# A change to a kernel

A Trainium2 kernel in raw Bass. Each change is traced through the code before it is run; then its result is given, and at the end why.

## The inputs

From the reference program:

~~~python
kernel_name = 'mk_pixart_seq_d1_seqx_r2_222b25'
~~~

The reference program's inputs, by name, type and shape:

~~~text
x: float32 [16, 256, 512]
cond_1024: float32 [16, 512]
ctx_1024: float32 [16, 256, 512]
L0_xcond_ln1_w: float32 [1024, 512]
L0_xcond_ln1_b: float32 [1024]
L0_xcond_ln2_w: float32 [1024, 512]
L0_xcond_ln2_b: float32 [1024]
L0_xcond_ln3_w: float32 [1024, 512]
L0_xcond_ln3_b: float32 [1024]
L0_xcond_qkv_w: float32 [1536, 512]
L0_xcond_sa_out_w: float32 [512, 512]
L0_xcond_q_w: float32 [512, 512]
L0_xcond_k_w: float32 [512, 512]
L0_xcond_v_w: float32 [512, 512]
L0_xcond_ca_out_w: float32 [512, 512]
L0_xcond_ffn_w1: float32 [2048, 512]
L0_xcond_ffn_b1: float32 [2048]
L0_xcond_ffn_w2: float32 [512, 2048]
L0_xcond_ffn_b2: float32 [512]
~~~

## The kernel

This version passes the check below. Parts that the changes do not touch are left out, as marked.

~~~python
from contextlib import ExitStack
import concourse.bass as bass
import numpy as np
from concourse import mybir
F32 = mybir.dt.float32
F32R = mybir.dt.float32r
ACT = mybir.ActivationFunctionType
ALU = mybir.AluOpType
AX = mybir.AxisListType
P = 128
EPS = 1e-5
ROPE_BASE = 10000.0
MATS = "qkvo"
KC = 4
T = 2
LAG = 13
WARM_START, WARM_X = 14, 14
LOW = 5
EARLY = 8
BY_ACT = 2
NE = 3
def stage_order(B):
    N = 2 * B
    places = {}
    def put(place, *step):
        places.setdefault(place, []).append(step)
    def weight_rows(place, rows, gap, lead):
        for n, row in enumerate(rows):
            put(place + gap * n - lead, "w_load", *row)
            put(place + gap * n, "w_high", *row)
            put(place + gap * n + LOW, "w_low", *row)
    def layer_rows(layer, m):
        return [(layer, m, c) for c in range(KC)]
    def spread(first, count, units):
        last = {}
        for n, unit in enumerate(units):
            place = first + n * count // len(units)
            put(place, *unit)
            last[unit[:4]] = place
        return last
    def project(m, i, t):
        return [("project", m, i, t, c) for c in range(KC)]
    def turns(last):
        for step, place in last.items():
            put(place + 5, "rope_high", *step[1:])
            put(place + 7, "rope_low", *step[1:])
            put(place + 7, "spill", *step[1:])
    def shares(*stretches):
        last = {}
        for first, count, units in stretches:
            last.update(spread(first, count, units))
        return last
    for i in range(-1, N):
        p, ahead = 48 * i, i + 2
        if 0 <= i < 4:
            n, h = 1 + i // 2, i % 2
            for c in range(KC):
                put(p + 20 if i == 0 else p - 14, "mod_load", n, h, c)
            for place, kind in ((30, "mod"), (31, "mod_copy"), (34, "mod_turn"), (35, "mod_add")):
                put(p + place, kind, n, h)
        if ahead < N + 2:
            late = {N: 26, N + 1: 14}.get(ahead, 0)
            steps = {2: (1, 3, 4, 8, 11), B + 1: (-3, 0, 1, 5, 8)}.get(ahead, (-13, -5, -4, 1, 5))
            for place, step in zip(steps, (("stats", ahead, 0), ("stats", ahead, 1), ("norm", ahead), ("scale", ahead, 0), ("scale", ahead, 1))):
                put(p + late + place, *step)
            x_place = p + late + (31 if ahead == B else 18 if B < ahead < N else 16)
            for half in range(2):
                put(x_place + 3 * half, "turn_x", ahead, half)
                put(x_place + 2 + 3 * half, "x_high", ahead, half)
                put(x_place + 4 + 3 * half, "x_low", ahead, half)
        if ahead < N:
            if ahead >= B:
                put(p - 10, "ctx_load", ahead)
                put(p + 9, "ctx_split", ahead)
            k, q, v = (project(m, ahead, 0) + project(m, ahead, 1) for m in "kqv")
            if ahead < B:
                turns(spread(p + 29, 13, k))
                spread(p + 66, 11, v)
            elif ahead == N - 1:
                turns(shares((p + 29, 7, k[:4]), (p + 60, 12, k[4:])))
                turns(shares((p + 46, 12, q[:4]), (p + 74, 10, q[4:])))
                shares((p + 96, 12, v[:4]), (p + 110, 14, v[4:]))
            else:
                turns(spread(p + 18, 11, k))
                spread(*((p + 42, 9, v) if ahead == B else (p + 42, 13, v)))
            if ahead < N - 1:
                turns(spread(*((p + 42, 13, q) if ahead < B else (p + 50, 10, q) if ahead == B else (p + 29, 13, q))))
        if i >= 1:
            put(p + 32, "res_load", i - 1)
            spread(p + 55, 9, [("project", "o", i - 1, t, c) for cs in (range(KC - 1), (KC - 1,)) for t in range(T) for c in cs])
            put(p + 66, "store", i - 1)
        if i == N - 1:
            put(p + 68, "res_load", i)
            for c in range(KC - 1):
                spread(p + (73, 81, 98)[c], 6, [("project", "o", i, t, c) for t in range(T)])
        if i == N - 1:
            for j, begins in enumerate(((28, 31, 34), (49, 56, 86))):
                for c in range(NE):
                    put(p + begins[c], "early", c, j)
        if i == B - 2:
            weight_rows(p + 6, layer_rows(1, "k"), 3, 8)
            weight_rows(p + 19, layer_rows(1, "q"), 3, 8)
            weight_rows(p + 28, layer_rows(1, "v"), 3, 8)
        if i == B:
            weight_rows(p + 66, layer_rows(1, "o"), 3, 8)
        if i == N - 2:
            weight_rows(p + 45, [("ffn", k, 0) for k in (0, 2, 4, 1, 3, 5, 6, 7)], 5, 15)
    for G in range(2 * N):
        for n, kind in ((24, "log"), (25, "max_split"), (30, "max_turn"), (31, "max_copy"), (32, "max_rows")):
            put(24 * G + n, kind, G)
    for quad in range(2, 4 * N):
        put(12 * quad - 20, "stack", "k", quad)
        put(12 * quad - 17, "stack", "q", quad)
    for G in range(2 * N):
        place = 3 * (8 * G + LAG + 8) + 2
        for n, kind in enumerate(("mix", "o_split", "o_low")):
            put(place + n, kind, G)
    rows = {m: layer_rows(0, m) for m in MATS}
    for c, row in enumerate(rows["o"]):
        put(4 * c + 4, "w_high", *row)
        put(4 * c + 4 + LOW, "w_low", *row)
    yield ("warm", WARM_START)
    yield ("ones",)
    for h in range(2):
        yield ("mod_load", 0, h, None)
        if h == 0:
            yield ("x_load", 0)
    for row in rows["k"]:
        yield ("w_load", *row)
    for row in rows["q"]:
        yield ("first_load", *row)
    for t in range(T):
        yield ("stats", 0, t)
    yield ("norm", 0)
    for t in range(T):
        yield ("scale", 0, t)
    def split(m, cs, after=None):
        for c in cs:
            yield ("w_high", *rows[m][c])
            yield ("w_low", *rows[m][c])
            if after:
                yield ("w_load", *rows[after][c])
    def rotated(m, t):
        for kind in ("rope_high", "rope_low", "spill"):
            yield (kind, m, 0, t)
    for h in range(2):
        yield ("mod", 0, h)
        yield ("mod_copy", 0, h)
        yield ("mod_turn", 0, h)
        yield ("mod_add", 0, h)
    yield from split("k", (0, 1))
    for half in range(2):
        yield ("turn_x", 0, half)
    for half in range(2):
        yield ("x_high", 0, half)
        yield ("x_low", 0, half)
    yield from split("k", (2, 3))
    yield ("warm", WARM_X)
    for row in rows["v"]:
        yield ("w_load", *row)
    yield from split("q", range(KC))
    early = [step for place in sorted(places) if place < -24 for step in places.pop(place)]
    turns_of_x = ("turn_x", "x_high", "x_low")
    yield from project("k", 0, 0)
    yield from (step for step in early if step[0] in ("stats", "norm"))
    yield from project("q", 0, 0)
    yield from (step for step in early if step[0] == "scale")
    yield from rotated("k", 0)
    yield from project("k", 0, 1)
    yield from rotated("q", 0)
    for quad in range(2):
        yield ("stack", "k", quad)
    yield from (step for step in early if step[0] in turns_of_x)
    yield from project("q", 0, 1)
    yield from rotated("k", 1)
    for quad in range(2):
        yield ("stack", "q", quad)
    yield from split("v", range(KC), "o")
    yield from rotated("q", 1)
    yield ("b1_load",)
    for place in sorted(place for place in places if place < 0):
        yield from places.pop(place)
    for t in range(T):
        yield from project("v", 0, t)
    HEADS = 16 * N
    for n in range(HEADS + LAG + 6):
        for part in range(3):
            if part == 0 and n < HEADS:
                yield ("scores", n)
            if part == 1 and n >= LAG and n - LAG < HEADS:
                yield ("weigh", n - LAG)
            if part == 2 and n < HEADS:
                yield ("total", n)
            for step in places.pop(3 * n + part, ()):
                yield step
    assert not places, places
    for t in range(T):
        yield ("project", "o", N - 1, t, KC - 1)
    yield ("store", N - 1)
def block_kernel(nc, x, condT, ctxT, lnT, lnb, attnT, w1T, b1, w2T, b2, cos, sin, pick, ident_in, x1, x2, out):
    B, L, D = x.shape
    H = 2 * pick.shape[1]
    HD = D // H
    HALF = HD // 2
    F = b1.shape[1] * P
    HG = H // 2
    FC = F // P
    ROWS = 3 * HD
    OH = 4
    MROWS = ROWS + 2
    N_ITEMS = 2 * B
    order = list(stage_order(B))
    kinds = {}
    nth = {}
    for step in order:
        kinds[step[0]] = kinds.get(step[0], 0) + 1
        nth[step] = kinds[step[0]]
    products, raw_turn = {}, {}
    for step in order:
        if step[0] == "project" and step[4] == KC - 1:
            products[step[1:4]] = len(products) + 1
    ropes = {}
    for m, i, t in products:
        if m in "qk":
            ropes[m, i, t] = len(ropes) + 1
    values, sums = {}, {}
    for m, i, t in products:
        if m == "v":
            values[i, t] = len(values) + 1
        if m == "o":
            sums[i, t] = len(sums) + 1
    NW = 4
    slot_loads, turn = [0] * NW, 0
    for step in order:
        if step[0] == "w_load":
            slot = turn % NW
            turn += 1
        elif step[0] == "mod_load" and step[1]:
            slot = step[3]
        else:
            continue
        slot_loads[slot] += 1
        raw_turn[step] = (slot, slot_loads[slot])
    raw_before, held = {}, {}
    for step in order:
        if step in raw_turn:
            slot = raw_turn[step][0]
            raw_before[step] = held.get(slot)
            held[slot] = step
    bank_users = []
    for step in order:
        if step[0] == "turn_x":
            bank_users.append(step)
        elif (step[0] == "project" and step[4] == 0) or step[0] in ("mod", "mod_turn", "early"):
            bank_users.append(step)
    bank_turn = {step: n for n, step in enumerate(bank_users)}
    NB = 3
    score_users = [step for step in order if step[0] in ("scores", "weigh", "max_turn", "mix")]
    score_turn = {step: n for n, step in enumerate(score_users)}
    NS = 5
    with ExitStack() as whole:
        turned = {m: nc.dram_tensor(f"{m}_turned", (2, D, 2, L), F32, kind="Internal").ap() for m in "qk"}
        def sem(name):
            return whole.enter_context(nc.semaphore(name))
        def keep(name, shape, dt=F32):
            return whole.enter_context(nc.sbuf_tensor(name, shape, dt))
        ident = keep("ident", [P, P])
        gb = keep("gb", [P, 3, 2 * KC, B])
        neg_half = keep("neg_half", [P, 4])
        w_hi, w_lo = (keep(f"w_{part}", [P, 4 * KC, D], F32R) for part in ("hi", "lo"))
        xx_hi, xx_lo = (keep(f"xx_{part}", [P, 2, KC, L], F32R) for part in ("hi", "lo"))
        res = keep("res", [P, T, D])
        b1_sb = keep("b1_sb", [P, F // P])
        x_out, b1_in = sem("x_out"), sem("b1_in")
        v_kept = [keep(f"v_kept{n}", [P, T, D]) for n in range(2)]
        def early_hidden(c):
            return v_kept[c // 2][:, c % 2, :]
        def hidden_row(k):
            c = k // 2
            if k % 2 == 0:
                return w1T[:, c * P:(c + 1) * P].rearrange("(k p) f -> p k f", p=P)
            return w2T[c * P:(c + 1) * P, :]
        def hidden_view(k, raw):
            return raw.rearrange("p (k f) -> p k f", k=KC) if k % 2 == 0 else raw
        w_split = sem("w_split")
        with ExitStack() as stage:
            def sb(name, shape, dt=F32):
                return stage.enter_context(nc.sbuf_tensor(name, shape, dt))
            w_raw = sb("w_raw", [P, NW, D])
            ln_b = sb("ln_b", [P, 3, 2 * KC])
            cond_sb = sb("cond_sb", [P, (KC + 1) * B])
            cos_sb = sb("cos_sb", [P, L])
            sin_sb = sb("sin_sb", [P, L])
            xn = sb("xn", [P, T, D])
            stats = sb("stats", [P, T, 6])
            mv = sb("mv", [P, T, 2])
            rstd_in = sb("rstd_in", [P, T])
            rstd = sb("rstd", [P, T])
            xT = sb("xT", [P, KC, L])
            (x_hi, ctx_hi), (x_lo, ctx_lo) = ([both[:, n, :, :] for n in range(2)] for both in (xx_hi, xx_lo))
            rope_c = [sb(f"rope_c{n}", [P, 2, L]) for n in range(2)]
            rope_s = sb("rope_s", [P, 2, L])
            NT = 2
            rot_hi, rot_lo = (sb(f"rot_{part}", [P, NT, 2, L], F32R) for part in ("hi", "lo"))
            NQ = 6
            qT = sb("qT", [MROWS, NQ, OH, L], F32R)
            kT = sb("kT", [MROWS, NQ, OH, L], F32R)
            NV = 3
# ... lines 309 to 315 left out
            NP = 9
# ... lines 317 to 319 left out
            def psum(name, n):
                return stage.enter_context(nc.psum_tensor(name, [P, n, 512], F32))
# ... lines 322 to 335 left out
            STACKS = {"q": 2, "k": 3}
# ... lines 337 to 353 left out
            def by_halves(w, row, m):
                if m not in ("q", "k"):
                    return w[:, row, :]
                return w[:, row, :].rearrange("p (s h d) -> p h s d", s=2, d=HALF)
            def bank(step):
                return bank_turn[step] % NB
# ... lines 360 to 378 left out
            def score_bank(step):
                return score_turn[step] % NS
            def scores_left(step):
                n = score_turn[step] - NS
                if n < 0:
                    return None
                old = score_users[n]
                return {"scores": total_done, "weigh": exp_done, "max_turn": maxes_copied, "mix": o_lo_done}[old[0]], nth[old]
            def sides(m, i):
                if m == "o":
                    return o_hi, o_lo
                if i < B and i % 2 == 0 or B <= i < N_ITEMS and m in "kv" or i == N_ITEMS + 1:
                    return ctx_hi, ctx_lo
                return x_hi, x_lo
            def x_users(i):
                before = i - 2 if i < B or i > N_ITEMS else i - 1
                readers = "qkv" if before < B else "q" if i <= N_ITEMS else "kv"
                return max(products[m, before, t] for m in readers for t in range(T))
            def raw_row(layer, m, c):
                if (layer, m) == (0, "q"):
                    return first_q[c], first_q_in[c], 16
                slot, loads = raw_turn["w_load", layer, m, c]
                return w_raw[:, slot, :], raw_in[slot], 16 * loads
            def raw_left(step):
                old = raw_before[step]
                if old is None:
                    return None
                if old[0] == "w_load":
                    return w_split, nth["w_low", *old[1:]]
                return mod_turned, nth["mod_turn", *old[1:3]]
            def x_ready(m, i, c):
                if m == "o":
                    return o_lo_done, 2 * i + c // 2 + 1
                half = c // 2
                if m in "kv" and i >= B:
                    return ctx_low_done, 2 * (i - B) + half + 1
                return x_low_done, nth["x_low", i, half]
            def last_use(m, layer, c):
                return nth["project", m, layer * B + B - 1, 1, c]
            def rot_free(n):
                m, i, t = list(ropes)[n - 1 - NT]
                return spilled[m][t], 32 * (i + 1)
            def attention_tensor(eng):
                for step in order:
# ... lines 423 to 503 left out
                    elif kind == "max_turn":
                        G = step[1]
# ... lines 506 to 510 left out
                    elif kind == "weigh":
                        n = step[1]
                        quad, j = divmod(n, OH)
                        if n % HG == 0:
                            G = n // HG
# ... lines 516 to 522 left out
                    elif kind == "mix":
                        G = step[1]
# ... lines 525 to 538 left out
            def attention_scalar(eng):
# ... lines 540 to 542 left out
                for step in order:
# ... lines 544 to 582 left out
                    elif kind == "x_high":
# ... lines 584 to 588 left out
                        eng.activation(sides("q", i)[0][:, ks, :], xT[:, ks, :], ACT.Copy).then_inc(x_hi_done, 1)
                    elif kind == "ctx_split":
                        i = step[1]
                        eng.wait_ge(ctx_in, 16 * (i - B + 1))
# ... lines 593 to 603 left out
                    elif kind == "max_copy":
                        G = step[1]
# ... lines 606 to 610 left out
                    elif kind == "max_rows":
                        G = step[1]
# ... lines 613 to 631 left out
                    elif kind == "log":
                        G = step[1]
# ... lines 634 to 644 left out
                    elif kind == "o_split":
                        G = step[1]
# ... lines 647 to 653 left out
            def attention_vector(eng):
# ... lines 655 to 657 left out
                for step in order:
# ... lines 659 to 746 left out
                    elif kind == "max_split":
                        G = step[1]
# ... lines 749 to 759 left out
                    elif kind == "o_low":
                        G = step[1]
# ... lines 762 to 780 left out
            def attention_gpsimd(eng):
                eng.wait_ge(constants_set, 1)
                for step in order:
# ... lines 784 to 790 left out
                    elif kind == "x_low":
# ... lines 792 to 795 left out
                        eng.tensor_tensor(lo[:, ks, :], xT[:, ks, :], hi[:, ks, :].bitcast(F32), ALU.subtract).then_inc(x_low_done, 1)
                    elif kind == "ctx_split":
                        i = step[1]
                        for half in range(2):
# ... lines 800 to 816 left out
            def attention_sync(eng):
                def load_x(i):
                    layer, b = divmod(i, B)
                    if i:
                        eng.wait_ge(x_turned, nth["turn_x", i - 1, 1])
                    if layer:
                        eng.wait_ge(x_out, 16 * (i - B + 1))
                    eng.dma_start(xn[:, :, :], (x, x1, x2)[layer][b].rearrange("(t p) d -> p t d", p=P)).then_inc(x_in, 16)
                eng.dma_start(cond_sb[:, 0:KC * B].rearrange("p (c b) -> p c b", b=B), condT.rearrange("(c p) b -> p c b", p=P)).then_inc(small_in["cond"], 16)
                for step in order:
# ... lines 827 to 846 left out
                    elif kind == "w_load":
# ... lines 848 to 853 left out
                        else:
                            eng.dma_start(w_raw[:, slot, :],
                                          attnT[layer, MATS.index(m), c * P:(c + 1) * P, :]).then_inc(raw_in[slot], 16)
                    elif kind == "ctx_load":
                        i = step[1]
                        eng.wait_ge(x_low_done, nth["x_low", i - 1, 1])
# ... lines 860 to 908 left out
        with ExitStack() as stage:
            def sb(name, shape, dt=F32):
                return stage.enter_context(nc.sbuf_tensor(name, shape, dt))
            U = 4 * P
            UT = U // P
            NU = B * L // U
            PER = U // L
            PAIRS = FC // 2
            W_PLACE = {1: 0, 2: 1, 4: 2, 5: 3, 6: 4, 7: 5, 3: 6}
            X_PLACE = {n: n - 1 for n in range(1, 8)}
            PRODUCTS = ((1, 2, 5, 6), (7,), (4, 3))
            BANK = {5: 1, 3: 1, 2: 2}
            OPENS = (1, 5, 2)
            X_ORDER = (1, 2, 3, 7, 5, 6, 4)
            NX = len(X_ORDER)
            WF = 2 * P
            cw_hi, cw_lo = ([sb(f"cw_{part}{n}", [P, 7 * WF], F32R) for n in range(2)] for part in ("hi", "lo"))
            s_sb = sb("s_sb", [P, 4, WF])
            NR = 4
# ... lines 928 to 938 left out
            def factors(part, kept):
                return [[kept[:, n // 2, 2 * (n % 2):2 * (n % 2) + 2, :] if s == 0 and n < 4 else sb(f"xf_{part}{s}{n}", [P, 2, L], F32R)
                         for n in range(7)] for s in range(2)]
            xf_hi, xf_lo = factors("hi", xx_hi), factors("lo", xx_lo)
            NH = 3
# ... lines 944 to 947 left out
            ps_y = stage.enter_context(nc.psum_tensor("ps_y", [P, UT, 512], F32))
            ps_h = stage.enter_context(nc.psum_tensor("ps_h", [P, 4, 512], F32))
# ... lines 950 to 959 left out
            def down_row(c):
                return 2 * c + 1 if 2 * c + 1 < EARLY else c + EARLY // 2 if c + EARLY // 2 < 4 * KC else 2 * (c + EARLY // 2 - 4 * KC)
            def up_place(c):
                n = c - EARLY // 2
                return divmod(n, 3) if n < 6 else (1, n - 6) if n < 9 else (0, n - 9)
            def up_row(c):
                if 2 * c < EARLY:
                    return w_hi[:, 2 * c, :], w_lo[:, 2 * c, :]
                buffer, n = up_place(c)
                cols = slice(n * D, (n + 1) * D)
                return cw_hi[buffer][:, cols], cw_lo[buffer][:, cols]
            def row_of(k):
                if k % 2 == 0:
                    return up_row(k // 2)
                return w_hi[:, down_row(k // 2), :], w_lo[:, down_row(k // 2), :]
            def factor_buffer(p):
                return (p + 1) % 2
            def pair_raw(p, n):
                return 2 * FC - EARLY + 2 * p + n
            def hidden_order():
                ahead = EARLY
                def next_x(u, first):
                    if u == NU:
                        return []
                    halves = [(j, half) for j in range(PER) for half in range(2)]
                    steps = [(place, ("norm", u, j)) for j, place in enumerate((2, 6))]
                    steps += [(place, ("scale", u, j)) for j, place in enumerate((3, 7))]
                    steps += [(place, ("turn", u, *jh)) for jh, place in zip(halves, (4, 5, 8, 9))]
                    steps += [(place, ("factor_low", u, n)) for n, place in enumerate((8, 9, 11, 12, 13, 14, 15))]
                    steps += [(place, ("factor", u, n)) for n, place in enumerate((6, 7, 10, 11, 12, 13, 14))]
                    if first == 0:
                        steps = [(place + (place < 10) - (step[0].startswith("factor") and step[2] == NX - 1), step) for place, step in steps]
                    return steps
# ... lines 993 to 995 left out
                for c in range(NE, FC):
                    if c == FC - 2:
                        yield ("weights", 0)
                    yield ("up", c)
                    while ahead < min(EARLY + 2 * (c - NE) + 4, 2 * FC):
                        yield ("split", ahead)
                        ahead += 1
                    for done in range(NE) if c == NE else (c - 1,) if c < FC - 1 else ():
                        yield ("down", 0, done)
# ... lines 1005 to 1030 left out
            def bank(p, n):
                return BANK[n] if n in BANK else 3 * (p % 2)
            def ups(p, n):
                return FC - NE + 7 * p + n
            def chunk_up(c):
                return c - NE + 1
            def gelus(a):
                if a < FC:
                    return a + 1
                p, n = divmod(a - FC, 2)
                return FC + 3 * p + 2 + n
            def downs(a):
                u, c = divmod(a, FC)
                if c == FC - 1:
                    return y_done, UT * (u + 1)
                return down_done, a + 1 - u
            def turned(u, j, half):
                return 2 * (PER * (u - 1) + j) + half + 1
            def hidden_tensor(eng):
                ahead = pairs_begun = 0
                for step in hidden:
                    if step[0] == "turn":
                        u, j, half = step[1:]
                        n = turned(u, j, half)
                        ahead = n
                        if n > 1:
                            eng.wait_ge(fx_full, n - 1)
# ... lines 1058 to 1078 left out
                    elif step[0] == "products":
# ... lines 1080 to 1088 left out
                        for n in PRODUCTS[part]:
                            if n == 2 and p:
                                eng.wait_ge(c_done, 3 * p - 2)
                            if n == 2 and ahead:
                                eng.wait_ge(fx_full, ahead)
                            if n == 5:
                                eng.wait_ge(*((c_done, 3 * p) if p else (gelu_done, FC)))
# ... lines 1096 to 1126 left out
            def weights_free(p):
                return ups(p - 2, 7) if p >= 2 else chunk_up(FC - 1) if p else chunk_up(FC - 4)
            def split_free(k):
                if k % 2 == 0:
                    c = k // 2
                    return max((chunk_up(old) for old in range(EARLY // 2, c) if up_place(old) == up_place(c)), default=0)
                row = down_row(k // 2)
                return chunk_up(row // 2) if NE <= row // 2 < EARLY // 2 else 0
            def hidden_scalar(eng):
                def round_hidden(a):
                    if a >= NH:
                        eng.wait_ge(*downs(a - NH))
                    eng.activation(h_hi[a % NH][:, :], h_sb[a % 2][:, :], ACT.Copy).then_inc(h_hi_done, 1)
                def copy_sum(p, n):
                    eng.wait_ge(up_done, ups(p, (1, 4, 5)[n]))
                    eng.activation(u_sb[n][:, :], ps_h[:, bank(p, 1), 0:L], ACT.Copy).then_inc(u_copied, 1)
                def second_chunk(p):
                    a = FC + 2 * p + 1
                    c = a % FC
                    eng.wait_ge(c_done, 3 * p + 3)
                    eng.activation(h_sb[1][:, :], h_sb[1][:, :], ACT.Gelu, bias=b1_sb[:, c:c + 1]).then_inc(gelu_done, 1)
                    eng.wait_ge(gelu_done, gelus(a))
                    round_hidden(a)
# ... lines 1150 to 1221 left out
            def factor_of(n):
                return (xb[0][0], xb[0][1], xb[1][1], t_sb, xb[1][0], t_sb, xb[0][1])[n]
            def factor_ready(u, n):
                if n < 3:
                    return fx_full, turned(u, *((0, 0), (0, 1), (1, 1))[n])
                return t_done, 4 * (u - 1) + n - 2
            def hidden_vector(eng):
                eng.memset(half_sb[:, :], -0.5).then_inc(half_set, 1)
                def rest_of_hidden(a):
                    eng.wait_ge(h_hi_done, a + 1)
                    eng.tensor_tensor(h_lo[a % NH][:, :], h_sb[a % 2][:, :], h_hi[a % NH][:, :].bitcast(F32),
                                      ALU.subtract).then_inc(h_lo_done, 1)
# ... lines 1234 to 1305 left out
                def residual(u, j):
                    eng.wait_ge(fres_in[j], 16 * (u + 1))
                    for t in range(j * T, (j + 1) * T):
                        eng.tensor_tensor(f_res[t], f_res[t], b2_sb[:, :], ALU.add).then_inc(b2_added, 1)
# ... lines 1310 to 1352 left out
                def load_residual(u):
                    if u in (0, NU - 1):
                        eng.wait_ge(x_out, 16 * N_ITEMS)
                    for j in range(PER):
                        into = res if j == 0 else f_more
                        if u == 0 and j:
                            eng.wait_ge(gelu_done, NE)
                        eng.dma_start(into[:, :, :], x2[u * PER + j].rearrange("(t p) d -> p t d", p=P)).then_inc(fres_in[j], 16)
                def load_x(u, j):
                    n = PER * (u - 1) + j
                    if n:
                        eng.wait_ge(fx_turned, 2 * n)
                    else:
                        eng.wait_ge(gelu_done, 2)
                    if u == NU - 1:
                        eng.wait_ge(x_out, 16 * N_ITEMS)
                    eng.dma_start(xn[:, :, :], x2[u * PER + j].rearrange("(t p) d -> p t d", p=P)).then_inc(fx_in, 16)
                def load_row(n):
                    k = n + EARLY if n < 2 * FC - EARLY else 2 * ((n - (2 * FC - EARLY)) % FC ^ 1)
                    if n >= NR:
                        old = n - NR
                        if old < 2 * FC - EARLY:
                            eng.wait_ge(f_split, old + 1)
                        else:
                            eng.wait_ge(cw_lo_done, 3 * ((old - (2 * FC - EARLY)) // 2 + 1))
                    eng.dma_start(hidden_view(k, raw[n % NR][:, :]), hidden_row(k)).then_inc(fraw_in[n % NR], 16)
# ... lines 1379 to 1416 left out
def rope_tables(length, half):
    inv_freq = (1.0 / np.float32(ROPE_BASE) ** (np.arange(half, dtype=np.float32) / np.float32(half))).astype(np.float32)
    ang = np.arange(length, dtype=np.float32)[None, :] * np.tile(inv_freq, P // half)[:, None]
    by = (2 * half) ** -0.25
    return (np.cos(ang) * by).astype(np.float32), (np.sin(ang) * by).astype(np.float32)
def kernel(x, cond_1024, ctx_1024, L0_xcond_ln1_w, L0_xcond_ln1_b, L0_xcond_ln2_w, L0_xcond_ln2_b,
# ... lines 1423 to 1427 left out
    B, L, D = a["x"].shape
# ... lines 1429 to 1435 left out
    arrays = {
# ... lines 1437 to 1448 left out
        "pick": np.tile(np.eye(D // (2 * half) // 2, dtype=np.float32), (2, 1)),
# ... lines 1450 to 1453 left out
    ins = [nc.dram_tensor(f"in_{n}", v.shape, mybir.dt.from_np(v.dtype), kind="ExternalInput").ap() for n, v in arrays.items()]
    x1, x2 = (nc.dram_tensor(n, (B, L, D), F32, kind="Internal").ap() for n in ("x_after_self", "x_after_cross"))
    out = nc.dram_tensor("out_y", (B, L, D), F32, kind="ExternalOutput").ap()
# ... lines 1457 to 1460 left out
~~~

## The check

Each version is built for the chip and then run in the instruction-level simulator with its race detector on. The run must end, and the outputs must be finite and agree with the reference within bounds. A version can fail by a data race, a semaphore race, a deadlock, NaN or inf, wrong values, a read of memory that it has not written, or a refusal by the build. The simulator fills memory that was never written with NaN and refuses most reads of bytes that still belong to an earlier tile.

## Change 1, to the kernel above

~~~diff
--- before.py
+++ after.py
@@ -60,6 +60,9 @@
                 put(p + place, kind, n, h)
         if ahead < N + 2:
             late = {N: 26, N + 1: 14}.get(ahead, 0)
+            held = {B: 24, B + 1: 18, B + 2: 12, B + 3: 6}.get(ahead, 0)
+            if ahead > B:
+                late += held
             steps = {2: (1, 3, 4, 8, 11), B + 1: (-3, 0, 1, 5, 8)}.get(ahead, (-13, -5, -4, 1, 5))
             for place, step in zip(steps, (("stats", ahead, 0), ("stats", ahead, 1), ("norm", ahead), ("scale", ahead, 0), ("scale", ahead, 1))):
                 put(p + late + place, *step)
@@ -70,8 +73,8 @@
                 put(x_place + 4 + 3 * half, "x_low", ahead, half)
         if ahead < N:
             if ahead >= B:
-                put(p - 10, "ctx_load", ahead)
-                put(p + 9, "ctx_split", ahead)
+                put(p - 10 + held, "ctx_load", ahead)
+                put(p + 9 + held, "ctx_split", ahead)
             k, q, v = (project(m, ahead, 0) + project(m, ahead, 1) for m in "kqv")
             if ahead < B:
                 turns(spread(p + 29, 13, k))
@@ -81,10 +84,10 @@
                 turns(shares((p + 46, 12, q[:4]), (p + 74, 10, q[4:])))
                 shares((p + 96, 12, v[:4]), (p + 110, 14, v[4:]))
             else:
-                turns(spread(p + 18, 11, k))
-                spread(*((p + 42, 9, v) if ahead == B else (p + 42, 13, v)))
+                turns(spread(p + 18 + held, 11, k))
+                spread(p + 42 + held, 9 if held else 13, v)
             if ahead < N - 1:
-                turns(spread(*((p + 42, 13, q) if ahead < B else (p + 50, 10, q) if ahead == B else (p + 29, 13, q))))
+                turns(spread(*((p + 42, 13, q) if ahead < B else (p + 29 + held, 13, q))))
         if i >= 1:
             put(p + 32, "res_load", i - 1)
             spread(p + 55, 9, [("project", "o", i - 1, t, c) for cs in (range(KC - 1), (KC - 1,)) for t in range(T) for c in cs])
@@ -98,9 +101,7 @@
                 for c in range(NE):
                     put(p + begins[c], "early", c, j)
         if i == B - 2:
-            weight_rows(p + 6, layer_rows(1, "k"), 3, 8)
-            weight_rows(p + 19, layer_rows(1, "q"), 3, 8)
-            weight_rows(p + 28, layer_rows(1, "v"), 3, 8)
+            weight_rows(p - 4, [row for m in "kqv" for row in layer_rows(1, m)], 5, 8)
         if i == B:
             weight_rows(p + 66, layer_rows(1, "o"), 3, 8)
         if i == N - 2:
~~~

### Trace

1. The hunks, in order.
 - Hunk 1: new `held` (24, 18, 12, 6 for items B to B+3). `late += held` only when `ahead > B`. It moves stats, norm, scale, `turn_x`, `x_high`, `x_low` (buffers `xn`, `xT`, `x_hi`, `x_lo`, the projection banks).
 - Hunk 2: `ctx_load` and `ctx_split` move by `held`, for item B as well (`ctx_hi`, `ctx_lo`, `ctx_in`, `ctx_low_done`).
 - Hunk 3: k and v of cross items move by `held`; v is spread over 9 places where held.
 - Hunk 4: q for cross items goes to `p + 29 + held`; item B gets 53 instead of 50.
 - Hunk 5: twelve layer-1 k, q, v rows in one train from `p - 4`, gap 5, lead 8 (`w_raw` slots, `w_hi`, `w_lo`, `w_split`).
 No shape or allocation changes. Every engine walks the one list `order`, so the new risk is a wait whose fulfilling step now lies later.

2. Size of B. `load_x` needs `x_out` at `16 * (i - B + 1)`. Item B needs the store of item 0, at place 48+66 = 114, before stats at 48(B-2)-13. B=4 gives 83, so B must be larger; B=8 fits, and `held` then never touches N or N+1. Places below are relative to p' = 48(B-2).

3. Weight train. Does a slot reload come before its split? Load n is at -12+5n, high at -4+5n, low at 1+5n. The same slot is loaded again at 8+5n, after low n. `raw_left` names `w_low` n, already earlier. First trip -12/-4/1, middle (n=5) 13/21/26, last (n=11) 43/51/56. The counts come from `slot_loads` and `nth`, rebuilt from the order. No inversion.

4. Are layer-0 rows overwritten before last use? Item B-1 has i = B-3. k projections end at -19 + 7*13//8 = -8, before -4. q runs from -6 to 5, before high at 16. v runs from 18 to 27, before high at 36. `last_use` therefore names earlier steps in all three.

5. Are layer-1 rows ready? k low ends at 16 and k(B) starts at 42. q low ends at 36 and q(B) starts at 53. v low ends at 56 and v(B) starts at 66. All in order.

6. Rotations and stacks. For item B, k ends at 51 and spills at 58; `stack k` is at 76. q ends at 64 and spills at 71; `stack q` is at 79. B+1: k 84 to 93, spill 100, stack 124; q 95 to 106, spill 113, stack 127. B+3 (base 144): q 179 to 190, spill 197, stack 223. These hold.

7. `x_hi` reuse through `x_users`. x_high(B) at 33 follows v(B-1) at 27. x_high(B+1) at 48+18+18+2 = 86 follows q(B) at 64. x_high(B+2) at 128 follows q(B+1) at 106. x_high(B+3) at 170 follows q(B+2) at 148. Producer before reader: x_low(B,1) at 38 against q 53; x_low(B+1,1) at 91 against 95; x_low(B+2,1) at 133 against 137. Closed.

8. `xn` reuse: `load_x` waits `x_turned` for turn_x(i-1,1). turn_x(B,1) at 34, stats(B+1) at 63; turn_x(B+1,1) at 87, stats(B+2) at 95; turn_x(B+2,1) at 129, stats(B+3) at 137. Closed.

9. `ctx_hi` reuse. split(B+1) at 75 against v(B) ending 73; split(B+2) at 117 against 115; split(B+3) at 159 against 157; split(B+4) at 201 against 199. Tight but ordered.

10. Where does raw context land? `ctx_load` carries `eng.wait_ge(x_low_done, nth["x_low", i - 1, 1])`. `x_low` reads `xT` and `x_hi`; waiting for the previous item's `x_low` protects `xT`, the one printed F32 staging tile of shape `[P, KC, L]` that fits `ctxT`. The DMA's destination line is left out, so this is an inference, but that wait has little other purpose. The cycle of `xT` is then: x_low(i-1), ctx_load(i), ctx_split(i), turn_x(i), x_high(i), x_low(i).

11. That cycle under the new places:
 - B+1: x_low(B,1) 38, load 56, split 75, turn_x 84.
 - B+2: 91, 98, 117, turn_x 126.
 - B+3: 133, 140, 159, turn_x 168.
 - B+4: 175, 182, 201, turn_x 210.
 - Item B: x_low(B-1,1) -25, load -10+24 = 14, split 9+24 = 33, but `x_place` is `p + late + 31` with late 0, so turn_x(B,0) is at 31.
 Only item B is inverted. Before the change split(B) stood at 9, well ahead of 31.

12. What follows at item B? At place 33 both x_high(B,0) (`x_place + 2`) and ctx_split(B) stand. Within one iteration the `x_high` put runs before the `ctx_split` put, so the list reads turn_x(B,0) 31, x_high(B,0) 33, ctx_split(B) 33, turn_x(B,1) 34.
 The copy of turn_x(B,0) into `xT` must be held until ctx_split(B) has read it. Could the k projections supply that order indirectly? For later cross items of the passing version, all but the last, turn_x and k both start at `p + 18` with turn_x put first, so k cannot order it and an explicit wait on the context split is needed.
 With that wait, the copying engine stands at turn_x(B,0) waiting for `ctx_low_done`. The scalar engine stands at x_high(B,0), whose `activation` reads `xT` and needs that copy. Its own `ctx_split` comes later, and its queue is strict FIFO, as the Trainium skill's page on the tensor engine states. GpSimd's half subtracts the high part which the scalar engine has not made. The three wait in a ring. If the scalar engine did the copy, it would wait on its own later step.

13. Could it be a race instead? If the copy had no wait on the split, turn_x(B,0) would overwrite `xT` while the context DMA lands or is still unread. The copy's waits are left out. The argument in step 12 favours an explicit wait, since a passing version under a race detector has to order those writes.

14. Ranking. Weight rows, projections, `x_hi`, `xn` and `ctx_hi` stay ordered. Item B's context split is behind its own `turn_x` and `x_high`: `held` delays the context but `if ahead > B` leaves x in place. The expected result is a deadlock at item B; a race on `xT` is the lesser possibility, and a pass needs context staging in some unseen buffer.

Verdict before the run: it deadlocks (chance of passing: 9 in 100).

### Result

The version deadlocked.

~~~text
DeadlockException: Deadlock detected!
simulate(): machine quiescent with 9 timeline(s) still parked — deadlock:
  Core 0: ACT waits for DVE, DVE waits for PL, PL waits for ACT.
  Core 0: ACT is stuck at I-14583 (EventSemaphore, just before kernel.py:590): x_full (Sem148) is 32 and must be >= 33. DVE I-18874 (TensorScalarPtr, kernel.py:779) would add 1, but comes 2 instructions after I-18872, where DVE is stuck; 35 more instructions would add to it.
  Core 0: DVE is stuck at I-18872 (EventSemaphore, just before kernel.py:779): ctx_low_done (Sem171) is 0 and must be >= 2. PL I-21352 (TensorTensor, kernel.py:803) would add 1, but PL is stuck at it; 31 more instructions would add to it.
  Core 0: PL is stuck at I-21352 (TensorTensor, kernel.py:803): ctx_hi_done (Sem150) is 0 and must be >= 1. ACT I-14587 (Activation, kernel.py:598) would add 1, but comes 3 instructions after I-14583, where ACT is stuck; 31 more instructions would add to it.
  Core 0: PE is stuck at I-5880 (EventSemaphore, just before kernel.py:521): total_done (Sem155) is 235 and must be >= 236. ACT I-14594 (Activation, kernel.py:630) would add 1, but comes 8 instructions after I-14583, where ACT is stuck; 276 more instructions would add to it.
  Core 0: SP is stuck at I-23068 (DMACopy, kernel.py:856): w_split (Sem102) is 22 and must be >= 23. DVE I-18876 (Tensor
~~~

## Trying a fix

Step 12 found this ring. ACT needs x_full 33 from DVE, DVE needs ctx_low_done 2 from PL, and PL needs ctx_hi_done 1 from ACT's later instruction. The change held item B's context but left its `31` unheld. The SP line is cut.

~~~diff
--- before.py
+++ after.py
@@ -67,5 +67,5 @@
             for place, step in zip(steps, (("stats", ahead, 0), ("stats", ahead, 1), ("norm", ahead), ("scale", ahead, 0), ("scale", ahead, 1))):
                 put(p + late + place, *step)
-            x_place = p + late + (31 if ahead == B else 18 if B < ahead < N else 16)
+            x_place = p + late + (18 + held if ahead == B else 18 if B < ahead < N else 16)
             for half in range(2):
                 put(x_place + 3 * half, "turn_x", ahead, half)
~~~

Item B now turns x at places 42 and 45, after its context split at 33. The last x_low is at 49, before q at 53, ctx_load of B+1 at 56 and its stats at 63, the spacing that B+1 already has. The bank order with k at 42 also matches later items. Left-out value and rotation buffers could still hide a fault, but the recounted order leaves little room for one. Chance of passing: 88 in 100.

The patched version passed the check.

The run confirms the reordered item B: no wait stayed unmet and no race showed; it was not run on a chip. The patch cures the fault and keeps every delay of the change. It gives up 11 places of lead for item B's x turns. The forecast's "the spacing that B+1 already has" is false for the stats: 63 is 14 places after `x_low` at 49, while 95 is 4 after 91.

## Why change 1 failed

All engines walk one `order`, so a step that waits on another must stand after it in that list, unless the two are on different engines and the awaited step, with all that it needs, can still run while the waiting engine stands. Before the change, item B's split at p+9 stood ahead of its `turn_x` at p+31; the change moved the split to p+33, behind `turn_x` and `x_high` of the first half, and so closed the ring. The rule comes from the message's waits and the code's single order. The Trainium skill's page on the tensor engine adds that the ScalarE, VectorE and GpSimdE queues are strict FIFO, so a chip should hang on the same unsatisfiable waits (not run).

The trace in hindsight. Steps 11 and 12 decided the case, and their places and order hold. Step 1 miscounts the hunks: the diff has four, and the changes it calls hunks 3 and 4 (k and v, then q) are one hunk. Nothing rests on that count.

Steps 10, 12 and 13 rested on left-out lines: the context's staging in `xT` and the copy's wait were inferred. The message settles the wait. The shared `xT` remains likely, since no printed line names the DMA's destination; the patched version's pass fits it but does not show it. Step 2 only offered "B=8 fits"; 1 plus 31 increments of `ctx_hi_done`, at two per item, point to B = 16, and no conclusion changes. The race kept open in step 13 was not what the run met.

To carry over. When a schedule edit delays one chain of steps, such as a context load and split, compare its new place with every step that waits on it and every step that it waits on, of the same item or another, counting put order where places tie, and check the first item, which may have its own constant.
